# A change to a kernel

A Trainium2 kernel in raw Bass. Each change is traced through the code before it is run; then its result is given, and at the end why.

## The inputs

The reference program's inputs, by name, type and shape:

~~~text
x: float32 [8, 1024, 256]
adj: float32 [8, 1024, 1024]
nodemask: float32 [8, 1024]
L0_gnn_Wqk: float32 [256, 512]
L0_gnn_Wv: float32 [256, 256]
L1_gnn_Wq: float32 [256, 256]
L1_gnn_bq: float32 [256]
L1_gnn_Wk: float32 [256, 256]
L1_gnn_bk: float32 [256]
L1_gnn_Wv: float32 [256, 256]
L1_gnn_bv: float32 [256]
L1_gnn_Wo: float32 [256, 256]
L1_gnn_bo: float32 [256]
L2_gnn_W1: float32 [512, 256]
L2_gnn_b1: float32 [512]
L2_gnn_gamma: float32 [512]
L2_gnn_beta: float32 [512]
L2_gnn_W2: float32 [256, 512]
L2_gnn_b2: float32 [256]
L3_gnn_Wq_w: float32 [256, 256]
L3_gnn_Wq_b: float32 [256]
L3_gnn_Wk_w: float32 [256, 256]
L3_gnn_Wk_b: float32 [256]
L3_gnn_Wv_w: float32 [256, 256]
L3_gnn_Wv_b: float32 [256]
~~~

## The kernel

This version passes the check below. Parts that the changes do not touch are left out, as marked.

~~~python
from contextlib import ExitStack
import concourse.bass as bass
from concourse import mybir
F32 = mybir.dt.float32
F32R = mybir.dt.float32r
ALU = mybir.AluOpType
ACT = mybir.ActivationFunctionType
AX = mybir.AxisListType
P = 128
HALF = 512
EPS = 1e-5
LOWEST = -3.0e38
TINY = 1.2e-38
HEAD_ORDER = (3, 7, 0, 4, 1, 5, 2, 6)
class Signal:
    def __init__(self, sem, per):
        self.sem, self.per = sem, per
    def __call__(self, b, n):
        return self.sem, b * self.per + n
def build_program(nc, x_in, adj_in, adjT_in, mask_in, wqkT0, wv0, w1attn, bq1, bk1, bv1, bo1,
                  w1T, b1, gamma, beta, w2T, b2, w3attn, bq3, bk3, bv3, out):
    B, N, D = x_in.shape
    NT = N // P
    DT = D // P
    NH = N // HALF
    TPH = HALF // P
    HID = w1T.shape[1]
    FT = HID // P
    HEADS = 8
    HD = D // HEADS
    HPG = P // HD
    GROUPS = HEADS // HPG
    UNITS = NT * HEADS
    BOTH = 6
    PTS = 8
    ZS = 3
    ORDER = HEAD_ORDER
    SCORE_SCALE = 2.0 * float(HD) ** -0.5
    W_SCALE = 1.0 / float(D) ** 0.5
    ctx = ExitStack()
    with ctx:
        def sb(name, shape, dt=F32, scope=ctx):
            return scope.enter_context(nc.sbuf_tensor(name, shape, dt))
        def signal(name, per):
            return Signal(ctx.enter_context(nc.semaphore(name)), per)
        adjT = sb("adjT", [P, NT, N])
        x = sb("x", [P, NT, D])
        ident = sb("ident", [P, P])
        ones = sb("ones", [P, P])
# ... lines 50 to 59 left out
        pick = sb("pick", [P, 4, P], F32R)
# ... lines 61 to 78 left out
        be = sb("be", [P, 2, NT])
# ... lines 80 to 82 left out
        def region(*layouts):
            got = []
            for i, layout in enumerate(layouts):
                with ExitStack() as scope:
                    got.append([sb(n if i == 0 else f"{n}_{i}", s, d, scope) for n, s, d in layout])
            sizes = [sum(_bytes(s) for _, s, _ in layout) for layout in layouts]
            sb(f"region_{layouts[0][0][0]}", [P, max(sizes) // 4])
            return got
        def _bytes(shape):
            n = 4
            for s in shape[1:]:
                n *= s
            return n
        (adj0, adj2) = region([("adjN", [P, NT, N], F32)],
                              [("H", [P, NT, N], F32R)])
        (adjN,), (H,) = adj0, adj2
        HW = D + 2
# ... lines 100 to 111 left out
        qS, kS = a1
        _, HT, Uh, Ul, A2T = a2
        _, _, t3T, v3, _, W3, W3v, M3 = a3
        wqk0s, betaB, w3s, bqk, gammaB, bvB, bv1c = asetup
        (p1a, p1b, p2, p2a, p2v, p3, p2c) = region(
            [("khi", [P, GROUPS, N], F32R), ("klo", [P, GROUPS, N], F32R),
             ("qhi", [P, GROUPS, N], F32R), ("qlo", [P, GROUPS, N], F32R), ("hT1", [P, DT, N], F32),
             ("W1", [P, 3, DT, D], F32)],
            [("PT", [P, PTS, NT, P], F32), ("Z", [P, ZS, N], F32), ("rs", [P, HEADS, HD], F32), ("Rs", [P, GROUPS, P], F32)],
            [("h2", [P, NT, HID], F32), ("h2T", [P, FT, N], F32)],
            [("hh", [P, NT, HW], F32R), ("hl", [P, NT, D], F32R), ("wB", [P, N], F32), ("junk", [P, N], F32)],
            [("Vh", [P, NT, D], F32R), ("Vl", [P, NT, D], F32R)],
            [("P3", [P, NH, NT, HALF], F32), ("E3", [P, 2, HALF], F32)],
            [("padc", [P, NH, NT, HALF], F32), ("shiftB", [P, 2, D], F32),
             ("b1B", [P, HID], F32)],
        )
        khi, klo, qhi, qlo, hT1, W1 = p1a
        PT, Z, rs, Rs = p1b
        h2, h2T = p2
        hh, hl, wB, junk = p2a
        Vh, Vl = p2v
        P3, E3 = p3
        _, shiftB, b1B = p2c
# ... lines 135 to 140 left out
        Wq1, Wk1, Wv1 = (W1[:, i] for i in range(3))
        ps = ctx.enter_context(nc.psum_tensor("ps", [P, 8, HALF], F32))
# ... lines 143 to 149 left out
        waited_pool = signal("waited_pool", 0)
        waited_sp = signal("waited_sp", 0)
        adj_in_s = signal("adj_in_s", 16)
        x_in_s = signal("x_in_s", 32)
        out_s = signal("out_s", 16)
        x_free = signal("x_free", 1)
        kS_in = [signal(f"kS_in{j}", 64) for j in range(HPG - 1)]
        qS_in = [[signal(f"qS_in{s}{j}", 64) for j in range(HPG - 1)] for s in range(NH)]
        last_ps = signal("last_ps", 2 * GROUPS * NH)
        lasts = signal("lasts", 2 * GROUPS * NH)
        w2_in = signal("w2_in", 48)
        wB_in = signal("wB_in", 16)
        w3_in = signal("w3_in", 48)
# ... lines 163 to 183 left out
        V_ps = signal("V_ps", NT)
        x0s = signal("x0s", NT)
        xbo = signal("xbo", 1)
        v_ps = signal("v_ps", NT)
        vs = signal("vs", NT)
        kq_ps = signal("kq_ps", 2 * GROUPS * NH)
        hi_s = signal("hi_s", 2 * GROUPS * NH)
        lo_s = signal("lo_s", 2 * GROUPS * NH)
# ... lines 192 to 196 left out
        PT_act = signal("PT_act", UNITS + UNITS // BOTH)
        PT_dve = signal("PT_dve", UNITS - UNITS // BOTH)
        pv_ps = signal("pv_ps", NT * GROUPS)
# ... lines 200 to 253 left out
        NW = 7 + 6 + 4
        def stand(engine, waited):
            engine.sem_inc(waited.sem, 1)
        INVERT, SPREAD, COPY, WEIGH, NORMALISE, PROJECT, ADD = 4, 5, 6, 6, 9, 10, 11
        PARTS = (NT // 2, NT // 2)
        STEPS = UNITS + HEADS + 2
        def group_due(u, lag):
            g, rest = divmod(u - lag, HPG)
            return g if rest == 0 and 0 <= g < NT * GROUPS else None
        def tile_due(u, lag):
            g = group_due(u, lag)
            return g // GROUPS if g is not None and g % GROUPS == GROUPS - 1 else None
        TBANKS = 3
        turns = []
# ... lines 268 to 272 left out
        def turn_bank(use):
            return 4 + turns.index(use) % TBANKS
        def sums_at(t):
            return (7, GROUPS * P) if t < NT - 1 else (0, 0)
        def out_bank(t):
            return turn_bank((t, "out")) if t < NT - 1 else 3
        def evacuates_both(u):
            return u % BOTH == BOTH - 1
        def by_act(u):
            return u + 1 + (u + 1) // BOTH
        def by_dve(u):
            return u + 1 - (u + 1) // BOTH
        KQ = ((0, 0, 0), (0, 0, 1), (0, 1, 0), (1, 0, 0), (1, 0, 1), (0, 1, 1), (1, 1, 0), (1, 1, 1))
        K_DONE, Q0_DONE = 5, 6
        H2T_AT = TPH + 2
        def last_of(n):
            return n // (GROUPS * NH), n // NH % GROUPS, n % NH
        def bank(t):
            return (4 + t) % NT
        def agg_bank(t):
            return t if t < 2 else 6 + t % 2
        def after(l, s):
            return NH * l + s + 1
        def rows(t):
            return slice(t * P, (t + 1) * P)
        def half(n):
            return slice(n * HALF, (n + 1) * HALF)
        def stacked(engine, b, u):
            if u == 0:
                for j in range(HPG - 1):
                    engine.wait_ge(*kS_in[j](b, 64))
            if u == PTS // 2:
                for s in range(NH):
                    for j in range(HPG - 1):
                        engine.wait_ge(*qS_in[s][j](b, 64))
        def heads_of(t):
            return t[:, :].rearrange("p (a n) -> p a n", n=P)
        block = ctx.enter_context(nc.Block())
        @block.sync
        def _(sp):
            def load(dst, src):
                sp.dma_start(dst, src).then_inc(weights_in.sem, 16)
# ... lines 315 to 326 left out
            def load_x(b):
                sp.dma_start(xn[:], x_in[bass.ds(b, 1)].rearrange("o (t p) d -> p (o t) d", p=P)).then_inc(x_in_s.sem, 16)
                sp.dma_start(mask[:], mask_in[bass.ds(b, 1)].rearrange("o p t -> p (o t)")).then_inc(x_in_s.sem, 16)
            def load_adj(b):
                sp.dma_start(adjN[:], adj_in[bass.ds(b, 1)].rearrange("o (t p) n -> p (o t) n", p=P)).then_inc(adj_in_s.sem, 16)
            def load_w1():
                for i in range(3):
                    sp.dma_start(W1[:, i], w1attn[i].rearrange("(t p) d -> p t d", p=P)).then_inc(w1_in.sem, 16)
            def load_adjT(b):
                sp.dma_start(adjT[:], adjT_in[bass.ds(b, 1)].rearrange("o (t p) n -> p (o t) n", p=P)).then_inc(adjT_in_s.sem, 16)
# ... lines 337 to 342 left out
            def batch(b, last):
                def stack(dst, parts, j, cols, done):
                    for r, src in enumerate(parts):
                        to = dst[HD * r:HD * r + HD].rearrange("p (g j) n -> p g j n", j=HPG)[:, :, j, cols]
                        sp.dma_start(to.bitcast(F32), src[HD * j:HD * j + HD, :, cols].bitcast(F32)).then_inc(done.sem, 16)
                sp.wait_ge(*lo_s(b, K_DONE))
                stand(sp, waited_sp)
                for j in range(HPG - 1):
                    stack(kS, (khi, khi, klo, klo), j, slice(0, N), kS_in[j])
                    if j == 0:
                        sp.wait_ge(*lo_s(b, Q0_DONE))
                        stand(sp, waited_sp)
                    stack(qS, (qhi, qlo, qhi, qlo), j, half(0), qS_in[0][j])
                sp.wait_ge(*lo_s(b, 2 * GROUPS * NH))
                stand(sp, waited_sp)
                for j in range(HPG - 1):
                    stack(qS, (qhi, qlo, qhi, qlo), j, half(1), qS_in[1][j])
                sp.wait_ge(*ctxs(b, NT))
                stand(sp, waited_sp)
                if not last:
                    load_w1()
                sp.dma_start(W1h[:], w1T.rearrange("(t p) d -> p t d", p=P)).then_inc(w2_in.sem, 16)
                sp.dma_start(W2g[:], w2T.rearrange("(t p) d -> p t d", p=P)).then_inc(w2_in.sem, 16)
                sp.dma_start(b1B[:], b1.partition_broadcast(P)).then_inc(w2_in.sem, 16)
                sp.dma_start(wB[:], adj_in[bass.ds(b, 1)][0, 0].partition_broadcast(P)).then_inc(wB_in.sem, 16)
                sp.wait_ge(*a3_ps(b, NT))
                stand(sp, waited_sp)
                for i, w in enumerate(w3attn):
                    sp.dma_start(W3v[:, :, 0:D] if i == 2 else W3[:, i], w.rearrange("(t p) d -> p t d", p=P)).then_inc(w3_in.sem, 16)
                if not last:
                    load_x(b + 1)
# ... lines 374 to 395 left out
            def norm_scale(b, l, *halves):
                for s in halves or range(NH):
                    of = slice(TPH * s, TPH * (s + 1))
                    pool.wait_ge(*mvs(b, TPH * after(l, s)))
                    stand(pool, waited_pool)
                    pool.tensor_scalar(ve[:, of], mv[:, of, 1], EPS, 1.0, ALU.add, ALU.mult).then_inc(ves.sem, 1)
                    pool.wait_ge(*ves(b, after(l, s)))
                    pool.tensor_tensor(rstd[:, of], ve[:, of], mhalf[:, of], ALU.pow).then_inc(rstds.sem, 1)
# ... lines 404 to 407 left out
                def negate_max(u):
                    pool.wait_ge(*zs(b, u + 1))
                    pool.tensor_tensor(nm[:, u:u + 1], nm[:, u:u + 1], minus[:], ALU.mult).then_inc(nms.sem, 1)
                def spread_sums(t):
                    pool.wait_ge(*invs(b, t + 1))
                    if t:
                        pool.wait_ge(*R_ps(b, t))
                    stand(pool, waited_pool)
                    pool.tensor_scalar(rs[:], sm[:, HEADS * t:HEADS * t + HEADS].unsqueeze(2).broadcast_to([P, HEADS, HD]),
                                       1.0, None, ALU.mult).then_inc(rss.sem, 1)
                def incidence(t, of):
                    done = pool.tensor_scalar(H[:, t, of], adjN[:, t, of], 0.0, 0.0, ALU.is_equal, ALU.is_equal)
                    if of.stop == N:
                        done.then_inc(Hs.sem, 1)
# ... lines 422 to 453 left out
        def _(dve):
# ... lines 455 to 476 left out
            def statistics(b, l, t, src):
                dve.bn_stats(stats[:, t], src).then_inc(stat.sem, 1)
            def aggregate(b, l, t):
                dve.wait_ge(*stat(b, NT * l + t + 1))
                stand(dve, waited_dve)
                dve.bn_aggr(mv[:, t], stats[:, t]).then_inc(mvs.sem, 1)
            def shift(b, l, s):
                of = slice(TPH * s, TPH * (s + 1))
                dve.wait_ge(*rstds(b, after(l, s)))
                dve.wait_ge(*mvs(b, TPH * after(l, s)))
                dve.scalar_tensor_tensor(nmr[:, of], mv[:, of, 0], -1.0, rstd[:, of], ALU.mult, ALU.mult).then_inc(nmrs.sem, 1)
            def norm0(b, t):
                if t == 0:
                    dve.wait_ge(*x_in_s(b, 32))
                if t < NT:
                    statistics(b, 0, t, xn[:, t])
                if 1 <= t <= NT:
                    aggregate(b, 0, t - 1)
                if t in (TPH + 2, NT + 2):
                    shift(b, 0, (t - 3) // TPH)
            def mask_h(b, t):
                dve.wait_ge(*hs(b, t + 1))
                dve.tensor_scalar(mh[:, t], h[:, t, 0:D], mask[:, t:t + 1], None, ALU.mult).then_inc(mhs.sem, 1)
            def hT_copies(b, n, s):
                for c in range(DT):
                    k = n * 2 * DT + s * DT + c
                    dve.wait_ge(*hT_ps(b, k + 1))
                    dve.tensor_copy((hT, hT1, hT)[n][:, c, half(s)], ps[:, 4 + 2 * s + c]).then_inc(hTs.sem, 1)
            def batch(b, last):
                def lower(lo, hi, t, upper_done, done):
                    dve.wait_ge(*upper_done(b, t + 1))
                    dve.scalar_tensor_tensor(lo[:, t], ps[:, bank(t), 0:D], be[:, 1, t:t + 1], hi[:, t].bitcast(F32),
                                             ALU.mult, ALU.subtract).then_inc(done.sem, 1)
# ... lines 510 to 532 left out
                def residual0(t):
                    dve.wait_ge(*V_ps(b, t // 2 * 2 + 2))
                    dve.scalar_tensor_tensor(x[:, t], ps[:, t // 2, (t % 2) * D:(t % 2 + 1) * D], sw[:, 3, t:t + 1],
                                             xn[:, t], ALU.mult, ALU.add).then_inc(x0s.sem, 1)
                def statistics1(t):
                    dve.wait_ge(*x0s(b, t + 1))
                    statistics(b, 1, t, x[:, t])
# ... lines 540 to 550 left out
                        shift(b, 1, 0)
                hT_copies(b, 1, 0)
                shift(b, 1, 1)
                def copy_v(s):
                    for t in range(TPH * s, TPH * (s + 1)):
                        dve.wait_ge(*v_ps(b, t + 1))
                        dve.tensor_copy(v[:, t], ps[:, 4 + t % 4, 0:D]).then_inc(vs.sem, 1)
                for n in range(2 * GROUPS * NH):
                    s, w, g = KQ[n]
                    bias, hi, lo = ((bk1c, khi, klo), (bq1c, qhi, qlo))[w]
                    if n == GROUPS:
                        hT_copies(b, 1, 1)
                    dve.wait_ge(*hi_s(b, n + 1))
                    dve.scalar_tensor_tensor(lo[:, g, half(s)], ps[:, n % 4], bias[:, g:g + 1],
                                             hi[:, g, half(s)].bitcast(F32), ALU.add, ALU.subtract).then_inc(lo_s.sem, 1)
                copy_v(0)
                copy_v(1)
                dve.wait_ge(*adj_in_s(b, 16))
                def evacuate(u):
                    if evacuates_both(u):
                        return
                    bank = turn_bank((u, 1))
                    stacked(dve, b, u)
                    dve.wait_ge(*T_ps(b, 2 * u + 2))
                    if u >= PTS:
                        dve.wait_ge(*pv_ps(b, (u - PTS) // HPG + 1))
                    dve.tensor_copy(PT[:, u % PTS, NT // 2:NT], heads_of(ps[:, bank])).then_inc(PT_dve.sem, 1)
                def inverse_sums(t):
                    of = slice(HEADS * t, HEADS * t + HEADS)
                    dve.wait_ge(*exps(b, HEADS * (t + 1)))
                    dve.reciprocal(sm[:, of], sm[:, of]).then_inc(invs.sem, 1)
                def normalise(t):
                    dve.wait_ge(*pv_ps(b, GROUPS * (t + 1)))
                    if t == NT - 1:
                        dve.wait_ge(*Rss(b, t + 1))
                    if t:
                        dve.wait_ge(*o_ps(b, t))
                    dve.tensor_tensor(ctxn[:], ps[:, 7, 0:GROUPS * P].rearrange("p (g n) -> p g n", n=P), Rs[:],
                                      ALU.mult).then_inc(ctxs.sem, 1)
                def add_output(t):
                    dve.wait_ge(*o_ps(b, t + 1))
                    if t == 0:
                        dve.wait_ge(*xbo(b, 1))
                    dve.tensor_tensor(x[:, t], ps[:, out_bank(t), 0:D], x[:, t], ALU.add).then_inc(x1s.sem, 1)
                def split_h(s, *tiles):
                    if TPH * s in tiles:
                        shift(b, 2, s)
                        dve.wait_ge(*nmrs(b, after(2, s)))
                    for t in tiles:
                        if t < TPH * (s + 1):
                            dve.tensor_scalar(h[:, t, 0:D], x[:, t], rstd[:, t:t + 1], nmr[:, t:t + 1], ALU.mult, ALU.add).then_inc(h_d.sem, 1)
                        if t > TPH * s:
                            dve.wait_ge(*h_d(b, t))
                            dve.wait_ge(*hhs(b, t))
                            dve.scalar_tensor_tensor(hl[:, t - 1], h[:, t - 1, 0:D], 0.0, hh[:, t - 1, 0:D].bitcast(F32),
                                                     ALU.max, ALU.subtract).then_inc(hls.sem, 1)
                for u in range(STEPS):
# ... lines 608 to 611 left out
                    if u < UNITS:
                        dve.wait_ge(*S_ps(b, u + 1))
                        if u >= ZS:
                            dve.wait_ge(*T_ps(b, 2 * (u - ZS) + 2))
                        stand(dve, waited_dve)
                        dve.tensor_tensor_reduce(Z[:, u % ZS], ps[:, 2 * (u % 2):2 * (u % 2) + 2].rearrange("p a n -> p (a n)"),
                                                 adjN[:, u // HEADS], SCORE_SCALE, LOWEST, ALU.mult, ALU.max,
                                                 nm[:, u:u + 1]).then_inc(zs.sem, 1)
                    if (t := tile_due(u, NORMALISE)) is not None:
                        normalise(t)
                    if (t := tile_due(u, ADD)) is not None:
                        add_output(t)
# ... lines 624 to 631 left out
                        inverse_sums(t)
                split_h(1, *range(TPH, NT + 1))
                for t in range(NT):
                    dve.tensor_scalar(HT[:, t], adjT[:, t], 0.0, None, ALU.not_equal).then_inc(HTs.sem, 1)
                for t in range(NT + 1):
                    if t < NT:
                        dve.wait_ge(*a1_ps(b, t + 1))
                        dve.tensor_scalar(be[:, 0, t:t + 1], ps[:, bank(t), D:D + 1], 1.0, None, ALU.max).then_inc(be_a.sem, 1)
                        dve.wait_ge(*be_a(b, t + 1))
                        dve.reciprocal(be[:, 1, t:t + 1], be[:, 0, t:t + 1]).then_inc(be_b.sem, 1)
# ... lines 642 to 712 left out
                def mask_exp(n):
                    s, kt = n // NT, n % NT
                    dve.wait_ge(*e3s(b, n + 1))
                    dve.tensor_tensor(P3[:, s, kt], E3[:, n % 2], adjT[:, kt, half(s)], ALU.mult).then_inc(p3s.sem, 1)
                def finish(t):
                    dve.wait_ge(*o3_ps(b, t + 1))
                    dve.reciprocal(rden[:, t:t + 1], ps[:, 6 + t % 2, D:D + 1]).then_inc(rd3.sem, 1)
                    dve.wait_ge(*rd3(b, t + 1))
                    dve.scalar_tensor_tensor(x[:, t], ps[:, 6 + t % 2, 0:D], rden[:, t:t + 1], x[:, t], ALU.mult,
                                             ALU.add).then_inc(x3s.sem, 1)
# ... lines 723 to 738 left out
        def _(act):
            def normalise(b, l, src, tiles=range(NT)):
                for t in tiles:
                    if t % TPH == 0:
                        act.wait_ge(*nmrs(b, after(l, t // TPH)))
                    act.activation(h[:, t, 0:D], src[:, t], ACT.Relu, bias=nmr[:, t:t + 1],
                                   scale=rstd[:, t:t + 1]).then_inc(hs.sem, 1)
            def batch(b, last):
                def hT_copies(s):
                    for c in range(DT):
                        act.wait_ge(*hT_ps(b, s * DT + c + 1))
                        act.activation(hT[:, c, half(s)], ps[:, 4 + 2 * s + c], ACT.Copy).then_inc(hTs.sem, 1)
                hT_copies(0)
                hT_copies(1)
                for t in range(NT):
                    act.wait_ge(*g_ps(b, t + 1))
                    if t == 0:
                        act.wait_ge(*chain(b, 1))
                    act.activation(G[:, t], ps[:, 4 + t % 2, 0:D], ACT.Copy, scale=mask16[:, t:t + 1]).then_inc(gs.sem, 1)
                act.wait_ge(*nwms(b, 1))
                act.activation(sw[:, 2], sw[:, 0], ACT.Exp, bias=s1[:, 1:2], accum_out=s1[:, 2:3]).then_inc(es.sem, 1)
                normalise(b, 1, x)
                for n in range(2 * GROUPS * NH):
                    s, w, g = KQ[n]
                    bias, hi = ((bk1c, khi), (bq1c, qhi))[w]
                    act.wait_ge(*kq_ps(b, n + 1))
                    act.activation(hi[:, g, half(s)], ps[:, n % 4], ACT.Identity, bias=bias[:, g:g + 1]).then_inc(hi_s.sem, 1)
                for n in range(2 * GROUPS * NH):
                    w, g, s = last_of(n)
                    act.wait_ge(*last_ps(b, n + 1))
                    act.activation((kS, qS)[w][:, HPG * g + HPG - 1, half(s)], ps[:, n % 4], ACT.Copy).then_inc(lasts.sem, 1)
                def evacuate(u):
                    stacked(act, b, u)
                    for half_of_u in range(1 + evacuates_both(u)):
                        bank = turn_bank((u, half_of_u))
                        act.wait_ge(*T_ps(b, 2 * u + half_of_u + 1))
                        if u >= PTS:
                            act.wait_ge(*pv_ps(b, (u - PTS) // HPG + 1))
                        first = NT // 2 * half_of_u
                        act.activation(PT[:, u % PTS, first:first + NT // 2], heads_of(ps[:, bank]), ACT.Copy).then_inc(PT_act.sem, 1)
                for u in range(STEPS):
                    if (t := tile_due(u, COPY)) is not None:
                        act.wait_ge(*R_ps(b, t + 1))
# ... lines 782 to 787 left out
                                       accum_out=sm[:, u:u + 1]).then_inc(exps.sem, 1)
                    if 1 <= u < UNITS + 1:
                        evacuate(u - 1)
                act.wait_ge(*pv_ps(b, NT * GROUPS - 1))
                act.activation(hh[:, :, D:HW], ones[:, 0:2 * NT].rearrange("p (t c) -> p t c", c=2), ACT.Copy).then_inc(ones_h.sem, 1)
                for t in range(NT):
                    if t % TPH == 0:
# ... lines 795 to 805 left out
                def copy_h2T(s):
                    for f in range(FT):
                        n = FT * s + f
                        act.wait_ge(*h2T_ps(b, n + 1))
                        act.activation(h2T[:, f, half(s)], ps[:, 4 + n % 4], ACT.Copy).then_inc(h2Ts.sem, 1)
# ... lines 811 to 845 left out
        def _(pe):
            def product(dst, pairs):
                for i, (lhsT, rhs) in enumerate(pairs):
                    mm = pe.matmul(dst, lhsT, rhs, start=(i == 0), stop=(i == len(pairs) - 1))
                return mm
# ... lines 851 to 866 left out
            def keep_warm(bank, count):
                for _ in range(count):
                    pe.matmul(ps[:, bank], ident[:], adjT[:, 0, half(0)], start=True, stop=True)
            def transpose_h(b, k, s):
                for c in range(DT):
                    for a in range(TPH):
                        t = TPH * s + a
                        pe.wait_ge(*hs(b, NT * k + t + 1))
                        mm = pe.transpose(ps[:, 4 + 2 * s + c, rows(a)], h[:, t, rows(c)], ident[:])
                    mm.then_inc(hT_ps.sem, 1)
            def batch(b):
                def aggregates(t):
                    if t >= 4:
                        pe.wait_ge(*wrs(b, t - 1))
                    product(ps[:, agg_bank(t), 0:D], [(adjT[:, j, rows(t)], mh[:, j]) for j in range(NT)]).then_inc(agg_ps.sem, 1)
# ... lines 882 to 893 left out
                def values(t):
                    product(ps[:, t // 2, (t % 2) * D:(t % 2 + 1) * D],
                            [(hT[:, c, rows(t)], W0[:, c, D:2 * D]) for c in range(DT)]).then_inc(V_ps.sem, 1)
# ... lines 897 to 903 left out
                for t in range(2, NT):
                    values(t)
                keep_warm(6, 3)
                def project_v(s):
                    for t in range(TPH * s, TPH * (s + 1)):
                        if t >= 4:
                            pe.wait_ge(*vs(b, t - 3))
                        product(ps[:, 4 + t % 4, 0:D], [(hT1[:, c, rows(t)], Wv1[:, c]) for c in range(DT)]).then_inc(v_ps.sem, 1)
                transpose_h(b, 1, 0)
                keep_warm(6, 1)
                pe.wait_ge(*hTs(b, 3 * DT))
                pe.wait_ge(*x0s(b, NT))
                pe.wait_ge(*w1_in(b, 48))
                for n in range(2 * GROUPS * NH):
                    s, w, g = KQ[n]
                    if n == GROUPS:
                        transpose_h(b, 1, 1)
                    if s == 1:
                        pe.wait_ge(*hTs(b, 4 * DT))
                    if n >= 4:
                        pe.wait_ge(*lo_s(b, n - 3))
                    product(ps[:, n % 4], [((Wk1, Wq1)[w][:, c, rows(g)], hT1[:, c, half(s)]) for c in range(DT)]).then_inc(kq_ps.sem, 1)
                project_v(0)
                pe.wait_ge(picks.sem, 16)
                for n in range(2 * GROUPS * NH):
                    w, g, s = last_of(n)
                    pe.wait_ge(*lo_s(b, 2 * GROUPS * NH))
                    if n >= 4:
                        pe.wait_ge(*lasts(b, n - 3))
                    if n == GROUPS * NH:
                        project_v(1)
                    hi, lo = ((khi, klo), (qhi, qlo))[w]
                    product(ps[:, n % 4], [(pick[:, 2 * w], hi[:, g, half(s)]), (pick[:, 2 * w + 1], lo[:, g, half(s)])]).then_inc(last_ps.sem, 1)
                def scores(u):
                    t, hd = u // HEADS, ORDER[u % HEADS]
                    if u >= 2:
                        pe.wait_ge(*zs(b, u - 1))
                    if hd < HPG - 1:
                        if t == 0:
                            pe.wait_ge(*kS_in[hd](b, 64))
                        if t % TPH == 0:
                            pe.wait_ge(*qS_in[t // TPH][hd](b, 64))
                    for s in range(NH):
                        mm = pe.matmul(ps[:, 2 * (u % 2) + s], qS[:, hd, rows(t)], kS[:, hd, half(s)], start=True, stop=True)
                    mm.then_inc(S_ps.sem, 1)
                def wait_bank(use):
                    if turns.index(use) < TBANKS:
                        return
                    n, what = turns[turns.index(use) - TBANKS]
                    if what == "out":
                        pe.wait_ge(*x1s(b, n + 1))
                    elif what == 0 or evacuates_both(n):
                        pe.wait_ge(*PT_act(b, by_act(n) - (what == 0 and evacuates_both(n))))
                    else:
                        pe.wait_ge(*PT_dve(b, by_dve(n)))
                def transposes(u):
                    pe.wait_ge(*exps(b, u + 1))
                    for s in range(2):
                        wait_bank((u, s))
                        for a in range(NT // 2):
                            mm = pe.transpose(ps[:, turn_bank((u, s)), rows(a)], Z[:, u % ZS, rows(NT // 2 * s + a)], ident[:])
                        mm.then_inc(T_ps.sem, 1)
                def spread_inverses(t):
                    pe.wait_ge(*rss(b, t + 1))
                    at, first = sums_at(t)
                    for g in range(GROUPS):
                        mm = pe.matmul(ps[:, at, first + P * g:first + P * (g + 1)],
                                       rs[:, HPG * g:HPG * (g + 1)].rearrange("p h d -> p (h d)"), ident[:], start=True, stop=True)
                    mm.then_inc(R_ps.sem, 1)
                def weighted_values(g, part):
                    if part == 0:
                        pe.wait_ge(*PT_act(b, by_act(HPG * g + HPG - 1)))
                        pe.wait_ge(*PT_dve(b, by_dve(HPG * g + HPG - 1)))
                        t = g // GROUPS
                        if g % GROUPS and t < NT - 1:
                            pe.wait_ge(*Rss(b, t + 1))
                        if g % GROUPS == 0 and t:
                            pe.wait_ge(*ctxs(b, t))
                    for kt in range(sum(PARTS[:part]), sum(PARTS[:part + 1])):
                        for j in range(HPG):
                            hd = ORDER[HPG * (g % GROUPS) + j]
                            mm = pe.matmul(ps[HD * j:HD * j + HD, 7, P * (g % GROUPS):P * (g % GROUPS + 1)],
                                           v[:, kt, HD * hd:HD * hd + HD], PT[:, (HPG * g + j) % PTS, kt],
                                           start=(kt == 0), stop=(kt == NT - 1))
                    if part == len(PARTS) - 1:
                        mm.then_inc(pv_ps.sem, 1)
                def project(t):
                    pe.wait_ge(*ctxs(b, t + 1))
                    if t < NT - 1:
                        wait_bank((t, "out"))
                    product(ps[:, out_bank(t), 0:D], [(ctxn[:, g], Wo1[:, g]) for g in range(GROUPS)]).then_inc(o_ps.sem, 1)
                pe.wait_ge(*vs(b, NT))
                pe.wait_ge(*lasts(b, 2 * GROUPS * NH))
                scores(0)
                scores(1)
                for u in range(STEPS):
                    if (t := tile_due(u, PROJECT)) is not None:
                        project(t)
                    if u == 0:
# ... lines 1003 to 1005 left out
                    for part in range(len(PARTS)):
                        if (g := group_due(u, WEIGH + part)) is not None:
                            weighted_values(g, part)
                    if 0 < u < UNITS:
                        transposes(u)
                    if (t := tile_due(u, SPREAD)) is not None:
                        spread_inverses(t)
                def sum_up(dst, lhs, rhs, ready, bank_free, done, tail=2):
                    def step(n, j):
                        for i in ((0, 1) if j == 0 else (1, 0)):
                            mm = pe.matmul(dst(n, i), lhs(n, j, i), rhs(n, j, i), start=(j == 0 and i == 0),
                                           stop=(j == NT - 1 and i == 0))
                        return mm
# ... lines 1019 to 1033 left out
                def of_edges(hi, lo, width):
                    return (lambda t, i: ps[:, bank(t), 0:(D, width)[i == 0]], lambda t, j, i: H[:, j, rows(t)],
                            lambda t, j, i: (hi, lo)[i][:, j])
                def of_nodes(hi, lo):
                    return (lambda t, i: ps[:, bank(t), 0:D], lambda t, j, i: HT[:, j, rows(t)],
                            lambda t, j, i: (hi, lo)[i][:, j])
# ... lines 1040 to 1113 left out
def kernel(x, adj, nodemask, L0_gnn_Wqk, L0_gnn_Wv, L1_gnn_Wq, L1_gnn_bq, L1_gnn_Wk, L1_gnn_bk, L1_gnn_Wv,
# ... lines 1115 to 1119 left out
    def T(a):
        return np.ascontiguousarray(np.asarray(a).T)
    def columns(a):
        a = np.asarray(a)
        return np.swapaxes(a.reshape(*a.shape[:-1], -1, P), -1, -2)
# ... lines 1125 to 1137 left out
    t = {n: nc.dram_tensor(n, a.shape, mybir.dt.from_np(a.dtype), kind="ExternalInput").ap() for n, a in arrays.items()}
    out = nc.dram_tensor("out", arrays["x_in"].shape, F32, kind="ExternalOutput").ap()
# ... lines 1140 to 1146 left out
~~~

## The check

Each version is built for the chip and then run in the instruction-level simulator with its race detector on. The run must end, and the outputs must be finite and agree with the reference within bounds. A version can fail by a data race, a semaphore race, a deadlock, NaN or inf, wrong values, a read of memory that it has not written, or a refusal by the build. The simulator fills memory that was never written with NaN and refuses most reads of bytes that still belong to an earlier tile. The race detector takes semaphore waits and drains, with what follows from them, as order. Queue order serves between TensorE's matmuls and transposes, except in the row-tile case below; on another engine it does not order a compute instruction's write after an earlier compute instruction's read, whatever the distance. It also counts as data races, when nothing orders them, two engines on one PSUM bank and 32-partition quadrant, reads included; two matmuls from different row tiles of one tiling mode into one bank and quadrant; and two Pool instructions in which different Q7 cores both read or both write the same 16 partitions, the cores being counted from each operand's start partition. A wait on an engine's compute instruction covers its earlier compute instructions. Most reads of SBUF or PSUM bytes last written under another tensor's name are refused, padding included.

## Change 1, to the kernel above

~~~diff
--- before.py
+++ after.py
@@ -33,8 +33,13 @@
     UNITS = NT * HEADS
     BOTH = 6
     PTS = 8
+    PTA = 5
     ZS = 3
     ORDER = HEAD_ORDER
+    KQ = ((0, 0, 0), (0, 0, 1), (0, 1, 0), (1, 0, 0), (1, 0, 1), (0, 1, 1), (1, 1, 0), (1, 1, 1))
+    KQ_BANK = (0, 1, 2, 3, 0, 1, 6, 7)
+    KQ_FIRST = 6
+    LASTS = ((0, 0, 0, 4, 4), (0, 0, 1, 5, 4), (1, 0, 0, 3, 4), (0, 1, 0, 6, 5), (0, 1, 1, 7, 5), (1, 1, 0, 4, 6))
     SCORE_SCALE = 2.0 * float(HD) ** -0.5
     W_SCALE = 1.0 / float(D) ** 0.5
     ctx = ExitStack()
@@ -43,7 +48,6 @@
             return scope.enter_context(nc.sbuf_tensor(name, shape, dt))
         def signal(name, per):
             return Signal(ctx.enter_context(nc.semaphore(name)), per)
-        adjT = sb("adjT", [P, NT, N])
         x = sb("x", [P, NT, D])
         ident = sb("ident", [P, P])
         ones = sb("ones", [P, P])
@@ -93,6 +97,9 @@
             for s in shape[1:]:
                 n *= s
             return n
+        (adjT0, adjT1) = region([("adjT", [P, NT, N], F32)],
+                                [("PTa", [P, PTA, NT, P], F32), ("Z", [P, ZS, N], F32)])
+        (adjT,), (PTa, Z) = adjT0, adjT1
         (adj0, adj2) = region([("adjN", [P, NT, N], F32)],
                               [("H", [P, NT, N], F32R)])
         (adjN,), (H,) = adj0, adj2
@@ -117,7 +124,7 @@
             [("khi", [P, GROUPS, N], F32R), ("klo", [P, GROUPS, N], F32R),
              ("qhi", [P, GROUPS, N], F32R), ("qlo", [P, GROUPS, N], F32R), ("hT1", [P, DT, N], F32),
              ("W1", [P, 3, DT, D], F32)],
-            [("PT", [P, PTS, NT, P], F32), ("Z", [P, ZS, N], F32), ("rs", [P, HEADS, HD], F32), ("Rs", [P, GROUPS, P], F32)],
+            [("stacked", [P, 4, GROUPS, N], F32), ("PTb", [P, PTS - PTA, NT, P], F32), ("rs", [P, HEADS, HD], F32), ("Rs", [P, GROUPS, P], F32)],
             [("h2", [P, NT, HID], F32), ("h2T", [P, FT, N], F32)],
             [("hh", [P, NT, HW], F32R), ("hl", [P, NT, D], F32R), ("wB", [P, N], F32), ("junk", [P, N], F32)],
             [("Vh", [P, NT, D], F32R), ("Vl", [P, NT, D], F32R)],
@@ -126,7 +133,7 @@
              ("b1B", [P, HID], F32)],
         )
         khi, klo, qhi, qlo, hT1, W1 = p1a
-        PT, Z, rs, Rs = p1b
+        _, PTb, rs, Rs = p1b
         h2, h2T = p2
         hh, hl, wB, junk = p2a
         Vh, Vl = p2v
@@ -153,10 +160,11 @@
         x_in_s = signal("x_in_s", 32)
         out_s = signal("out_s", 16)
         x_free = signal("x_free", 1)
-        kS_in = [signal(f"kS_in{j}", 64) for j in range(HPG - 1)]
-        qS_in = [[signal(f"qS_in{s}{j}", 64) for j in range(HPG - 1)] for s in range(NH)]
-        last_ps = signal("last_ps", 2 * GROUPS * NH)
-        lasts = signal("lasts", 2 * GROUPS * NH)
+        kS_in = [[signal(f"kS_in{s}{j}", 64) for j in range(HPG - 1)] for s in range(NH)]
+        qS_in = [[signal(f"qS_in{s}{j}", 64) for j in range(HPG - 1 + s)] for s in range(NH)]
+        last_ps = signal("last_ps", len(LASTS))
+        lasts = signal("lasts", len(LASTS))
+        adjT_back = signal("adjT_back", 32)
         w2_in = signal("w2_in", 48)
         wB_in = signal("wB_in", 16)
         w3_in = signal("w3_in", 48)
@@ -184,8 +192,8 @@
         V_ps = signal("V_ps", NT)
         x0s = signal("x0s", NT)
         xbo = signal("xbo", 1)
-        v_ps = signal("v_ps", NT)
-        vs = signal("vs", NT)
+        v_ps = signal("v_ps", NT // 2)
+        vs = signal("vs", NT // 2)
         kq_ps = signal("kq_ps", 2 * GROUPS * NH)
         hi_s = signal("hi_s", 2 * GROUPS * NH)
         lo_s = signal("lo_s", 2 * GROUPS * NH)
@@ -256,6 +264,7 @@
             engine.sem_inc(waited.sem, 1)
         INVERT, SPREAD, COPY, WEIGH, NORMALISE, PROJECT, ADD = 4, 5, 6, 6, 9, 10, 11
         PARTS = (NT // 2, NT // 2)
+        V_AT = 2
         STEPS = UNITS + HEADS + 2
         def group_due(u, lag):
             g, rest = divmod(u - lag, HPG)
@@ -282,11 +291,7 @@
             return u + 1 + (u + 1) // BOTH
         def by_dve(u):
             return u + 1 - (u + 1) // BOTH
-        KQ = ((0, 0, 0), (0, 0, 1), (0, 1, 0), (1, 0, 0), (1, 0, 1), (0, 1, 1), (1, 1, 0), (1, 1, 1))
-        K_DONE, Q0_DONE = 5, 6
         H2T_AT = TPH + 2
-        def last_of(n):
-            return n // (GROUPS * NH), n // NH % GROUPS, n % NH
         def bank(t):
             return (4 + t) % NT
         def agg_bank(t):
@@ -297,14 +302,9 @@
             return slice(t * P, (t + 1) * P)
         def half(n):
             return slice(n * HALF, (n + 1) * HALF)
-        def stacked(engine, b, u):
-            if u == 0:
-                for j in range(HPG - 1):
-                    engine.wait_ge(*kS_in[j](b, 64))
-            if u == PTS // 2:
-                for s in range(NH):
-                    for j in range(HPG - 1):
-                        engine.wait_ge(*qS_in[s][j](b, 64))
+        def PT(u):
+            slot = u % PTS
+            return PTa[:, slot] if slot < PTA else PTb[:, slot - PTA]
         def heads_of(t):
             return t[:, :].rearrange("p (a n) -> p a n", n=P)
         block = ctx.enter_context(nc.Block())
@@ -345,26 +345,40 @@
                     for r, src in enumerate(parts):
                         to = dst[HD * r:HD * r + HD].rearrange("p (g j) n -> p g j n", j=HPG)[:, :, j, cols]
                         sp.dma_start(to.bitcast(F32), src[HD * j:HD * j + HD, :, cols].bitcast(F32)).then_inc(done.sem, 16)
-                sp.wait_ge(*lo_s(b, K_DONE))
+                def stack_k(s, j):
+                    stack(kS, (khi, khi, klo, klo), j, half(s), kS_in[s][j])
+                def stack_q(s, j):
+                    stack(qS, (qhi, qlo, qhi, qlo), j, half(s), qS_in[s][j])
+                sp.wait_ge(*lo_s(b, 2))
                 stand(sp, waited_sp)
                 for j in range(HPG - 1):
-                    stack(kS, (khi, khi, klo, klo), j, slice(0, N), kS_in[j])
-                    if j == 0:
-                        sp.wait_ge(*lo_s(b, Q0_DONE))
-                        stand(sp, waited_sp)
-                    stack(qS, (qhi, qlo, qhi, qlo), j, half(0), qS_in[0][j])
-                sp.wait_ge(*lo_s(b, 2 * GROUPS * NH))
+                    stack_k(0, j)
+                sp.wait_ge(*lo_s(b, 5))
                 stand(sp, waited_sp)
                 for j in range(HPG - 1):
-                    stack(qS, (qhi, qlo, qhi, qlo), j, half(1), qS_in[1][j])
+                    stack_k(1, j)
+                    if j == 0:
+                        sp.wait_ge(*lo_s(b, 6))
+                        stand(sp, waited_sp)
+                    stack_q(0, j)
+                sp.wait_ge(*lo_s(b, 8))
+                stand(sp, waited_sp)
+                for j in range(HPG):
+                    stack_q(1, j)
+                def reload_adjT(tiles):
+                    sp.dma_start(adjT[:, tiles], adjT_in[bass.ds(b, 1)].rearrange("o (t p) n -> p (o t) n", p=P)[:, tiles]).then_inc(adjT_back.sem, 16)
+                sp.wait_ge(*pv_ps(b, NT * GROUPS - 1))
+                stand(sp, waited_sp)
+                reload_adjT(slice(0, NT // 2))
                 sp.wait_ge(*ctxs(b, NT))
                 stand(sp, waited_sp)
-                if not last:
-                    load_w1()
+                reload_adjT(slice(NT // 2, NT))
+                sp.dma_start(wB[:], adj_in[bass.ds(b, 1)][0, 0].partition_broadcast(P)).then_inc(wB_in.sem, 16)
                 sp.dma_start(W1h[:], w1T.rearrange("(t p) d -> p t d", p=P)).then_inc(w2_in.sem, 16)
                 sp.dma_start(W2g[:], w2T.rearrange("(t p) d -> p t d", p=P)).then_inc(w2_in.sem, 16)
                 sp.dma_start(b1B[:], b1.partition_broadcast(P)).then_inc(w2_in.sem, 16)
-                sp.dma_start(wB[:], adj_in[bass.ds(b, 1)][0, 0].partition_broadcast(P)).then_inc(wB_in.sem, 16)
+                if not last:
+                    load_w1()
                 sp.wait_ge(*a3_ps(b, NT))
                 stand(sp, waited_sp)
                 for i, w in enumerate(w3attn):
@@ -551,30 +565,25 @@
                         shift(b, 1, 0)
                 hT_copies(b, 1, 0)
                 shift(b, 1, 1)
-                def copy_v(s):
-                    for t in range(TPH * s, TPH * (s + 1)):
-                        dve.wait_ge(*v_ps(b, t + 1))
-                        dve.tensor_copy(v[:, t], ps[:, 4 + t % 4, 0:D]).then_inc(vs.sem, 1)
-                for n in range(2 * GROUPS * NH):
+                def lower_kq(n):
                     s, w, g = KQ[n]
                     bias, hi, lo = ((bk1c, khi, klo), (bq1c, qhi, qlo))[w]
+                    dve.wait_ge(*hi_s(b, n + 1))
+                    dve.scalar_tensor_tensor(lo[:, g, half(s)], ps[:, KQ_BANK[n]], bias[:, g:g + 1],
+                                             hi[:, g, half(s)].bitcast(F32), ALU.add, ALU.subtract).then_inc(lo_s.sem, 1)
+                for n in range(KQ_FIRST):
                     if n == GROUPS:
                         hT_copies(b, 1, 1)
-                    dve.wait_ge(*hi_s(b, n + 1))
-                    dve.scalar_tensor_tensor(lo[:, g, half(s)], ps[:, n % 4], bias[:, g:g + 1],
-                                             hi[:, g, half(s)].bitcast(F32), ALU.add, ALU.subtract).then_inc(lo_s.sem, 1)
-                copy_v(0)
-                copy_v(1)
+                    lower_kq(n)
                 dve.wait_ge(*adj_in_s(b, 16))
                 def evacuate(u):
                     if evacuates_both(u):
                         return
                     bank = turn_bank((u, 1))
-                    stacked(dve, b, u)
                     dve.wait_ge(*T_ps(b, 2 * u + 2))
                     if u >= PTS:
                         dve.wait_ge(*pv_ps(b, (u - PTS) // HPG + 1))
-                    dve.tensor_copy(PT[:, u % PTS, NT // 2:NT], heads_of(ps[:, bank])).then_inc(PT_dve.sem, 1)
+                    dve.tensor_copy(PT(u)[:, NT // 2:NT], heads_of(ps[:, bank])).then_inc(PT_dve.sem, 1)
                 def inverse_sums(t):
                     of = slice(HEADS * t, HEADS * t + HEADS)
                     dve.wait_ge(*exps(b, HEADS * (t + 1)))
@@ -617,6 +626,8 @@
                         dve.tensor_tensor_reduce(Z[:, u % ZS], ps[:, 2 * (u % 2):2 * (u % 2) + 2].rearrange("p a n -> p (a n)"),
                                                  adjN[:, u // HEADS], SCORE_SCALE, LOWEST, ALU.mult, ALU.max,
                                                  nm[:, u:u + 1]).then_inc(zs.sem, 1)
+                    if KQ_FIRST <= (n := KQ_FIRST - 1 + u) < len(KQ):
+                        lower_kq(n)
                     if (t := tile_due(u, NORMALISE)) is not None:
                         normalise(t)
                     if (t := tile_due(u, ADD)) is not None:
@@ -632,6 +643,8 @@
                         inverse_sums(t)
                 split_h(1, *range(TPH, NT + 1))
                 for t in range(NT):
+                    if t % (NT // 2) == 0:
+                        dve.wait_ge(*adjT_back(b, 16 * (t // (NT // 2) + 1)))
                     dve.tensor_scalar(HT[:, t], adjT[:, t], 0.0, None, ALU.not_equal).then_inc(HTs.sem, 1)
                 for t in range(NT + 1):
                     if t < NT:
@@ -758,24 +771,27 @@
                 act.wait_ge(*nwms(b, 1))
                 act.activation(sw[:, 2], sw[:, 0], ACT.Exp, bias=s1[:, 1:2], accum_out=s1[:, 2:3]).then_inc(es.sem, 1)
                 normalise(b, 1, x)
-                for n in range(2 * GROUPS * NH):
+                def upper_kq(n):
                     s, w, g = KQ[n]
                     bias, hi = ((bk1c, khi), (bq1c, qhi))[w]
                     act.wait_ge(*kq_ps(b, n + 1))
-                    act.activation(hi[:, g, half(s)], ps[:, n % 4], ACT.Identity, bias=bias[:, g:g + 1]).then_inc(hi_s.sem, 1)
-                for n in range(2 * GROUPS * NH):
-                    w, g, s = last_of(n)
+                    act.activation(hi[:, g, half(s)], ps[:, KQ_BANK[n]], ACT.Identity, bias=bias[:, g:g + 1]).then_inc(hi_s.sem, 1)
+                for n in range(KQ_FIRST):
+                    upper_kq(n)
+                for n, (w, g, s, at, _) in enumerate(LASTS):
                     act.wait_ge(*last_ps(b, n + 1))
-                    act.activation((kS, qS)[w][:, HPG * g + HPG - 1, half(s)], ps[:, n % 4], ACT.Copy).then_inc(lasts.sem, 1)
+                    act.activation((kS, qS)[w][:, HPG * g + HPG - 1, half(s)], ps[:, at], ACT.Copy).then_inc(lasts.sem, 1)
+                def copy_v(n):
+                    act.wait_ge(*v_ps(b, n + 1))
+                    act.activation(v[:, 2 * n:2 * n + 2].rearrange("p t d -> p (t d)"), ps[:, 7], ACT.Copy).then_inc(vs.sem, 1)
                 def evacuate(u):
-                    stacked(act, b, u)
                     for half_of_u in range(1 + evacuates_both(u)):
                         bank = turn_bank((u, half_of_u))
                         act.wait_ge(*T_ps(b, 2 * u + half_of_u + 1))
                         if u >= PTS:
                             act.wait_ge(*pv_ps(b, (u - PTS) // HPG + 1))
                         first = NT // 2 * half_of_u
-                        act.activation(PT[:, u % PTS, first:first + NT // 2], heads_of(ps[:, bank]), ACT.Copy).then_inc(PT_act.sem, 1)
+                        act.activation(PT(u)[:, first:first + NT // 2], heads_of(ps[:, bank]), ACT.Copy).then_inc(PT_act.sem, 1)
                 for u in range(STEPS):
                     if (t := tile_due(u, COPY)) is not None:
                         act.wait_ge(*R_ps(b, t + 1))
@@ -788,7 +804,10 @@
                                        accum_out=sm[:, u:u + 1]).then_inc(exps.sem, 1)
                     if 1 <= u < UNITS + 1:
                         evacuate(u - 1)
-                act.wait_ge(*pv_ps(b, NT * GROUPS - 1))
+                    if KQ_FIRST + u < len(KQ):
+                        upper_kq(KQ_FIRST + u)
+                    if 0 <= u - V_AT < NT // 2:
+                        copy_v(u - V_AT)
                 act.activation(hh[:, :, D:HW], ones[:, 0:2 * NT].rearrange("p (t c) -> p t c", c=2), ACT.Copy).then_inc(ones_h.sem, 1)
                 for t in range(NT):
                     if t % TPH == 0:
@@ -904,50 +923,53 @@
                 for t in range(2, NT):
                     values(t)
                 keep_warm(6, 3)
-                def project_v(s):
-                    for t in range(TPH * s, TPH * (s + 1)):
-                        if t >= 4:
-                            pe.wait_ge(*vs(b, t - 3))
-                        product(ps[:, 4 + t % 4, 0:D], [(hT1[:, c, rows(t)], Wv1[:, c]) for c in range(DT)]).then_inc(v_ps.sem, 1)
+                def project_kq(n):
+                    s, w, g = KQ[n]
+                    product(ps[:, KQ_BANK[n]], [((Wk1, Wq1)[w][:, c, rows(g)], hT1[:, c, half(s)]) for c in range(DT)]).then_inc(kq_ps.sem, 1)
+                def project_v(n):
+                    if n:
+                        pe.wait_ge(*vs(b, n))
+                    else:
+                        pe.wait_ge(*lo_s(b, len(KQ)))
+                    for i in range(2):
+                        mm = product(ps[:, 7, i * D:(i + 1) * D], [(hT1[:, c, rows(2 * n + i)], Wv1[:, c]) for c in range(DT)])
+                    mm.then_inc(v_ps.sem, 1)
                 transpose_h(b, 1, 0)
                 keep_warm(6, 1)
                 pe.wait_ge(*hTs(b, 3 * DT))
                 pe.wait_ge(*x0s(b, NT))
                 pe.wait_ge(*w1_in(b, 48))
-                for n in range(2 * GROUPS * NH):
-                    s, w, g = KQ[n]
+                for n in range(KQ_FIRST):
                     if n == GROUPS:
                         transpose_h(b, 1, 1)
-                    if s == 1:
+                    if KQ[n][0] == 1:
                         pe.wait_ge(*hTs(b, 4 * DT))
                     if n >= 4:
                         pe.wait_ge(*lo_s(b, n - 3))
-                    product(ps[:, n % 4], [((Wk1, Wq1)[w][:, c, rows(g)], hT1[:, c, half(s)]) for c in range(DT)]).then_inc(kq_ps.sem, 1)
-                project_v(0)
+                    project_kq(n)
                 pe.wait_ge(picks.sem, 16)
-                for n in range(2 * GROUPS * NH):
-                    w, g, s = last_of(n)
-                    pe.wait_ge(*lo_s(b, 2 * GROUPS * NH))
-                    if n >= 4:
-                        pe.wait_ge(*lasts(b, n - 3))
-                    if n == GROUPS * NH:
-                        project_v(1)
+                for n, (w, g, s, at, split) in enumerate(LASTS):
+                    pe.wait_ge(*lo_s(b, split))
+                    if n == len(LASTS) - 1:
+                        pe.wait_ge(*lasts(b, 1))
                     hi, lo = ((khi, klo), (qhi, qlo))[w]
-                    product(ps[:, n % 4], [(pick[:, 2 * w], hi[:, g, half(s)]), (pick[:, 2 * w + 1], lo[:, g, half(s)])]).then_inc(last_ps.sem, 1)
+                    product(ps[:, at], [(pick[:, 2 * w], hi[:, g, half(s)]), (pick[:, 2 * w + 1], lo[:, g, half(s)])]).then_inc(last_ps.sem, 1)
                 def scores(u):
                     t, hd = u // HEADS, ORDER[u % HEADS]
                     if u >= 2:
                         pe.wait_ge(*zs(b, u - 1))
-                    if hd < HPG - 1:
-                        if t == 0:
-                            pe.wait_ge(*kS_in[hd](b, 64))
-                        if t % TPH == 0:
-                            pe.wait_ge(*qS_in[t // TPH][hd](b, 64))
+                    j = hd % HPG
+                    if hd < HPG - 1 and t == 0:
+                        for s in range(NH):
+                            pe.wait_ge(*kS_in[s][j](b, 64))
+                    if hd < len(qS_in[t // TPH]) and t % TPH == 0:
+                        pe.wait_ge(*qS_in[t // TPH][j](b, 64))
                     for s in range(NH):
                         mm = pe.matmul(ps[:, 2 * (u % 2) + s], qS[:, hd, rows(t)], kS[:, hd, half(s)], start=True, stop=True)
                     mm.then_inc(S_ps.sem, 1)
                 def wait_bank(use):
                     if turns.index(use) < TBANKS:
+                        pe.wait_ge(*(lasts(b, len(LASTS)) if turns.index(use) < 2 else lo_s(b, KQ_FIRST + 1)))
                         return
                     n, what = turns[turns.index(use) - TBANKS]
                     if what == "out":
@@ -975,6 +997,8 @@
                         pe.wait_ge(*PT_act(b, by_act(HPG * g + HPG - 1)))
                         pe.wait_ge(*PT_dve(b, by_dve(HPG * g + HPG - 1)))
                         t = g // GROUPS
+                        if g == 0:
+                            pe.wait_ge(*vs(b, NT // 2))
                         if g % GROUPS and t < NT - 1:
                             pe.wait_ge(*Rss(b, t + 1))
                         if g % GROUPS == 0 and t:
@@ -983,7 +1007,7 @@
                         for j in range(HPG):
                             hd = ORDER[HPG * (g % GROUPS) + j]
                             mm = pe.matmul(ps[HD * j:HD * j + HD, 7, P * (g % GROUPS):P * (g % GROUPS + 1)],
-                                           v[:, kt, HD * hd:HD * hd + HD], PT[:, (HPG * g + j) % PTS, kt],
+                                           v[:, kt, HD * hd:HD * hd + HD], PT(HPG * g + j)[:, kt],
                                            start=(kt == 0), stop=(kt == NT - 1))
                     if part == len(PARTS) - 1:
                         mm.then_inc(pv_ps.sem, 1)
@@ -992,10 +1016,13 @@
                     if t < NT - 1:
                         wait_bank((t, "out"))
                     product(ps[:, out_bank(t), 0:D], [(ctxn[:, g], Wo1[:, g]) for g in range(GROUPS)]).then_inc(o_ps.sem, 1)
-                pe.wait_ge(*vs(b, NT))
-                pe.wait_ge(*lasts(b, 2 * GROUPS * NH))
+                pe.wait_ge(*lasts(b, 3))
                 scores(0)
+                pe.wait_ge(*lasts(b, 4))
+                project_kq(KQ_FIRST)
+                pe.wait_ge(*lasts(b, len(LASTS)))
                 scores(1)
+                project_kq(KQ_FIRST + 1)
                 for u in range(STEPS):
                     if (t := tile_due(u, PROJECT)) is not None:
                         project(t)
@@ -1006,6 +1033,8 @@
                     for part in range(len(PARTS)):
                         if (g := group_due(u, WEIGH + part)) is not None:
                             weighted_values(g, part)
+                    if 0 <= u - V_AT < NT // 2:
+                        project_v(u - V_AT)
                     if 0 < u < UNITS:
                         transposes(u)
                     if (t := tile_due(u, SPREAD)) is not None:
~~~

### Trace

1. The diff, hunk by hunk.
 - Constants: `PTA = 5`, `KQ` moved, `KQ_BANK`, `KQ_FIRST = 6`, six-entry `LASTS`.
 - `adjT` moves into a region shared with `PTa` and `Z`. The p1b layout becomes `stacked`, `PTb`, `rs`, `Rs`.
 - Semaphores: `kS_in` per half and j, `qS_in[1]` with four entries, `last_ps`/`lasts` of 6, new `adjT_back` (32), `v_ps`/`vs` of 4.
 - `V_AT = 2`. `last_of` and `stacked()` are removed, and `PT(u)` is added.
 - SP: finer stacking, a two-part reload of `adjT`, and `wB` and `load_w1` reordered.
 - DVE: `copy_v` removed, `lower_kq` 6 and 7 moved into the step loop, waits on `adjT_back`.
 - ACT: `upper_kq` 6 and 7 and `copy_v` go into the loop, and the wait on `pv_ps` 15 is removed.
 - PE: `project_kq`, `project_v` in bank 7, new `LASTS` banks, new `wait_bank` waits.

2. Sizes. The widths used match N=1024, D=256: NT=8, DT=2, NH=2, HPG=4, GROUPS=2, UNITS=64, STEPS=74. `adjT` takes 32 KiB. `PTa` is 5*4 = 20 KiB and `Z` 12 KiB, which is 32 KiB exactly. p1a is 32+8+6 = 46 KiB, and p1b is 32+12+1+1 = 46 KiB. No growth. Five more semaphores are taken; the total is not visible.

3. Does `PTb` overwrite live bytes? Slots 5 and 6 lie on `hT1` (32 to 40 KiB), slot 7 on Wq/Wk, and `rs`/`Rs` on Wv. `project_v(3)` runs at PE step 5, before `transposes(5)`. Slot 5 is first written by ACT's `evacuate(5)` (5 % 6 == 5, so both halves), after `T_ps` 11, which covers `project_v(3)`. `rs` is written after `invs` 1, hence `exps` 8. ACT issued that after `copy_v(3)`, which waited for `v_ps` 4. Closed.

4. Does `Z` or `PTa` overwrite `adjT` in use? The first `Z` write waits for `S_ps` 1, after PE's `keep_warm(6, 1)` and aggregates. The `PTa` write waits for `T_ps`. Lines 1003 to 1005 are left out, so what runs there at u=0 is not claimed.

5. Splits against `LASTS`. KQ order gives n0 K g0 s0, n1 K g1 s0, n2 Q g0 s0, n3 K g0 s1, n4 K g1 s1, n5 Q g1 s0, n6 Q g0 s1, n7 Q g1 s1. The `LASTS` waits are 4, 4, 4, 5, 5, 6, and the needed counts are 1, 4, 3, 2, 5, 6. All are met. SP waits 2 for K half 0 (n0, n1), 5 for K half 1 (n3, n4), 6 for Q half 0 (n2, n5) and 8 for Q half 1. All are met.

6. Banks. `LASTS` uses 4, 5, 3, 6, 7, 4. Bank 3 held KQ 3, freed by `lo_s` 4. Banks 6 and 7 held the second transposes of `hT1`, and KQ 3 waited for `hTs` 4*DT. The last use of bank 4 waits for `lasts` 1. `scores(0)` writes banks 0 and 1, whose KQ 4 and 5 were released by `lo_s` 6. `project_kq(6)` takes bank 6 after `lasts` 4, and `project_kq(7)` takes bank 7 after `lasts` 6. Closed.

7. Scores. Unit 0 is head 3: K halves from `LASTS` 0 and 1, Q from 2, under `lasts(b, 3)`. Unit 1 is head 7: entries 3, 4, 5, under all six. At t=4, heads 3, 0, 1, 2 wait on `qS_in[1][3]`, `[0]`, `[1]`, `[2]`, and each precedes its partner 7, 4, 5, 6. Each of these semaphores is waited at its full 64. Closed.

8. Could the loop deadlock? `transposes(1)` takes bank 6 and waits for `lo_s` 7. That is DVE step 1, needing `hi_s` 7 from ACT step 0, needing `kq_ps` 7, issued before the loop. `project_v(0)` at step 2 waits for `lo_s` 8: DVE step 2, `hi_s` 8 from ACT step 1. ACT step 1 first does `evacuate(0)`, waiting for `T_ps` 1, whose bank 4 needs only `lasts`. `project_v(1)` waits for `vs` 1, from ACT step 2. No cycle in the printed lines.

9. `v` and bank 7. `copy_v` reads a whole bank, filled by two sequential 256-column products. The second `start` clears flags but not data, by the Trainium skill's PSUM page, so the first product survives. `weighted_values(0, 0)` at step 6 waits for `vs` 4 before reusing bank 7. Closed.

10. The removed ACT wait on `pv_ps` 15. `hh` now covers `khi` plus 64 bytes of `klo`, no longer PT slots. ACT's COPY of tile 7 at step 66 waits for `R_ps` 8, issued by PE at step 65, after group 14's last part at step 63. The stacking DMAs were waited for by PE before scores. Closed.

11. The reload of `adjT`, memory side. Tiles 0 to 3 are bytes 0 to 16 KiB, `PTa` slots 0 to 3, last read by group 14 (units 56 to 59). `sp.wait_ge(*pv_ps(b, NT * GROUPS - 1))` is 15, so groups 0 to 14 are done. Tiles 4 to 7 cover slot 4 and `Z`; `ctxs` 8 implies `pv_ps` 16 and every transpose. Nothing is overwritten early. `wB`, `b1B` and W1 also follow `ctxs` 8.

12. The reload, semaphore side. Both DMAs do `.then_inc(adjT_back.sem, 16)`. Between them SP waits only for `ctxs(b, NT)`, which does not follow from the first DMA's completion. DVE then does `dve.wait_ge(*adjT_back(b, 16 * (t // (NT // 2) + 1)))`: 16 at t=0, 32 at t=4. Can the second DMA's increments meet the wait for 16? DVE itself issues `ctxs` 8 at step 69, and the wait for 16 comes after the loop. The second DMA is therefore released before that wait and can be in flight at it. Nothing makes its issue follow DVE's wait.

13. Does the common SP queue order the two? The Trainium skill's DMA page says completion is not FIFO per issuing engine, and that two in-flight DMAs on one semaphore can let an intermediate wait pass early. It asks for one semaphore per in-flight slot. The detector's order comes from semaphore waits and drains, and neither lies between these DMAs. So 16 is ambiguous: either DMA's increments can supply it. The suspicion stands.

14. Other multi-DMA semaphores for comparison: `w1_in` is waited at 48, `x_in_s` at 32, and `kS_in` and `qS_in` at 64, each a full total. There any completion order gives the same meaning. The wait for 32 on `adjT_back` is also sound; only the one for 16 is not. The same ambiguity leaves DVE's read of tiles 0 to 3 without sure order after its DMA, a data race as a consequence.

15. Weighing. Banks, splits, regions and loop order close on the printed lines. The one fault is the wait for 16 on `adjT_back`, present on every batch and independent of timing. The wait itself is at fault before the read behind it, so a semaphore race should be reported first, with a data race on `adjT` as the alternative. Left-out uses of `adjT` between attention and reload remain unknown.

Verdict before the run: it fails with a semaphore race (chance of passing: 13 in 100).

### Result

The version failed with a semaphore race.

~~~text
SemaphoreRace: DVE (I-2229) waits for semaphore $128 adjT_back >= 16, which can be met by SP (I-163) (incremented it to 16) and also by SP (I-170) (incremented it to 32): on hardware the wait may pass after either.
~~~

## Trying a fix

Steps 12 and 13 found this fault: DVE's wait for 16 on `adjT_back` can be met by the first reload (I-163) or the second (I-170). The second's increments must be ordered after the first's. An SP wait between them does so without another semaphore; steps 14's full totals need nothing.

~~~diff
--- before.py
+++ after.py
@@ -371,4 +371,5 @@
                 stand(sp, waited_sp)
                 reload_adjT(slice(0, NT // 2))
+                sp.wait_ge(*adjT_back(b, 16))
                 sp.wait_ge(*ctxs(b, NT))
                 stand(sp, waited_sp)
~~~

SP issues the second reload only after the first has added its full 16, so the increments to 32 are ordered after those that DVE's wait for 16 counts. The wait stands before the `ctxs` wait and the existing `stand`, and depends only on a DMA already issued, so it adds no cycle. The count stays 32 per batch and no space is taken. The main risk is a fault hidden behind this one, such as a left-out use of `adjT` at step 0. Chance of passing: 72 in 100.

The patched version passed the check.

The pass confirms that an SP wait for 16 between the reloads clears the race; the patched version was not run on a chip. It is a cure, and the early first reload stays. It gives up the two reloads in flight together, and the later SP loads queue behind the wait as well. "The second's increments must be ordered after the first's" is too strong: order after DVE's wait, or a semaphore per reload, would serve too.

## Why change 1 failed

A wait for at least a count tolerates an increment that it did not count if that increment is ordered after the wait, or after the increments that the wait counted. The shared SP queue gives neither: by the Trainium skill's DMA page, completion is not FIFO per issuing engine. By that page a chip could be harmed too: DVE could build `HT` for tiles 0 to 3 from bytes not yet reloaded (not run). The kernel before the change kept `adjT` in its own buffer and had no such reload.

The trace in hindsight. Steps 12 and 13 decided it, and their conclusions hold. One clause of step 13 is wrong as written: a semaphore wait does lie between the two DMAs, SP's wait for `ctxs(b, NT)`, as step 12 says. It does not follow from the first DMA's completion, so it does not order the increments. Recounted: 46 KiB in both p1a and p1b, five more semaphores, `ctxs` 8 at DVE step 69, and group 14 in slots 0 to 3. The bank numbers in step 8 rest on the partly left-out `turns` list, and step 2 infers N=1024 and D=256. Step 4 left open what PE runs at u=0. The patched version adds only one SP wait, late in the batch, so its pass supports the closures in steps 3 to 11 under the checker. It also eases the doubt about unseen `adjT` uses and the semaphore total.

To carry over. When a load is split into several DMAs on one semaphore, check every wait below the full total. The later DMA's increments have to be ordered after that wait or after the increments it counts, for instance by a wait on the issuing engine before the later DMA; otherwise the wait has to be for the full total, or each part needs its own semaphore, even on one issuing queue.
